# A change to a kernel

A Trainium2 kernel in raw Bass. Each change is traced through the code before it is run; then its result is given, and at the end why.

## The kernel

This version passes the check below. Parts that the changes do not touch are left out, as marked.

~~~python
import concourse.bass as bass
from concourse import mybir
from contextlib import ExitStack
import numpy as np
fp32 = mybir.dt.float32
bf16 = mybir.dt.bfloat16
i32 = mybir.dt.int32
ALU = mybir.AluOpType
ACT = mybir.ActivationFunctionType
AX = mybir.AxisListType
P = 128
N_NODES = 6250
# ... lines 13 to 15 left out
TILES = 1568
# ... lines 17 to 25 left out
VW = 8
EP = 16
EPOCHS = TILES // EP
MASK_PARTS = 4
MASK_TILES = EP // MASK_PARTS
BLOCKS = -(-TILES // P)
SRC_BUCKETS = -(-N_NODES // P)
GROUP_ROWS = 512
GROUP_UNROLL = 16
GROUP_ROUNDS = -(-((N_EDGES + SRC_BUCKETS * (GROUP_ROWS - 1)) // GROUP_ROWS) // GROUP_UNROLL)
GROUPS_MAX = GROUP_ROUNDS * GROUP_UNROLL
TRASH = GROUPS_MAX * GROUP_ROWS
MSG = 162
# ... lines 39 to 47 stand in the diff
LAST_QUAD = N_EDGES // QUAD_EDGES
NODE_BUCKETS = -(-N_NODES // 32)
# ... lines 50 to 52 left out
class Grouping:
    def __init__(self, name, shift, by_tile):
        self.name, self.shift, self.by_tile = name, shift, by_tile
        self.width = 1 << shift
        self.buckets = -(-N_NODES // self.width)
        self.step = SPAN // self.width
        self.tiles = -(-N_EDGES // P)
        self.tile_cols = -(-(self.tiles + ROUND) // P)
        most = self.tiles + self.buckets // self.step if by_tile else self.buckets + N_EDGES // P
        self.visits = -(-most // ROUND) * ROUND
        self.cols = -(-self.visits // P)
class Rank:
# ... lines 65 to 70 left out
def alloc_rank(ctx, nc, g, banks, counts_only, stage="", beside=None, room=None):
    R = Rank()
    def sb(n, s, d=fp32):
        return ctx.enter_context(nc.sbuf_tensor(f"{stage}{g.name}_{n}", s, d))
    def sem(n):
        return nc.alloc_semaphore(name=f"{stage}{g.name}_{n}")
    R.digits = beside.digits if beside else sb("digits", [P, 2, TILES], bf16)
    R.onehot_hi = sb("onehot_hi", [P, 2, GROUPS, HI], bf16)
    R.onehot_lo = sb("onehot_lo", [P, 2, GROUPS, LO], bf16)
    R.by_group = sb("by_group", [P, Q, LO])
    R.small = sb("small", [P, 16, LO]) if room is None else room(16 * LO).rearrange("p (a l) -> p a l", l=LO)
    R.small_i = sb("small_i", [P, 2, LO], i32)
    row = P * g.tile_cols if g.by_tile else g.buckets
    R.vb_row = sb("vb_row", [P, row + 1])
    R.s_row = sb("s_row", [P, g.buckets])
    R.ds_row = sb("ds_row", [P, row])
    R.mask = sb("mask", [P, row])
    R.junk = sb("junk", [P, row])
    R.ones = sb("ones", [P, row])
    R.vtab = sb("vtab", [P, 4, g.cols])
    R.vtab_i = sb("vtab_i", [P, g.cols], i32)
    if not counts_only:
        R.digit_i = beside.digit_i if beside else sb("digit_i", [P, TILES], i32)
        R.hi_t = sb("hi_t", [P, Q, P], bf16)
        R.hi_t32 = sb("hi_t32", [P, Q, P])
        R.earlier = sb("earlier", [P, GROUPS, P], bf16)
        R.count = sb("count", [P, Q, 4, LO]) if room is None else room(Q * 4 * LO).rearrange("p (q g l) -> p q g l", q=Q, g=4)
        R.fresh = sb("fresh", [P, Q, 4, LO]) if room is None else room(Q * 4 * LO).rearrange("p (q g l) -> p q g l", q=Q, g=4)
        R.picked = sb("picked", [P, GROUPS, LO]) if room is None else room(GROUPS * LO).rearrange("p (g l) -> p g l", l=LO)
        R.pos_f = sb("pos_f", [P, TILES]) if room is None else room(TILES)
        R.ps_t, R.ps_eq, R.ps_g, R.ps_h, R.ps_s = banks
    if g.by_tile:
        R.tile_last = sb("tile_last", [P, g.tile_cols])
        R.last_row = sb("last_row", [P, row + 1])
        R.steps_i = sb("steps_i", [P, row], i32)
    R.s_onehot_ready = sem("onehot_ready")
    R.s_onehot_counted = sem("onehot_counted")
    R.s_counted = sem("counted")
    R.s_sums_ready = sem("sums_ready")
    R.s_sums_done = sem("sums_done")
    R.s_hi_t_ps = sem("hi_t_ps")
    R.s_hi_t_ready = sem("hi_t_ready")
    R.s_eq_ps = sem("eq_ps")
    R.s_earlier_ready = sem("earlier_ready")
    R.s_hist_ps = sem("hist_ps")
    R.s_count_ready = sem("count_ready")
    R.s_rank_ps = sem("rank_ps")
    R.s_rank_read = sem("rank_read")
    R.s_dve = sem("dve")
    R.s_digits = sem("digits")
    R.s_tables_ready = sem("tables_ready")
    R.s_tables_out = sem("tables_out")
    R.s_rows_in = sem("rows_in")
    R.s_visits_ready = sem("visits_ready")
    R.s_visits_out = sem("visits_out")
# ... lines 126 to 137 left out
        last = nc.vector.tensor_tensor(
            tile[:, par, :, :], R.digits[:, d, bass.ds(step * GROUPS, GROUPS)].unsqueeze(2).broadcast_to([P, GROUPS, size]),
            C["iota"][:, 0:size].unsqueeze(1).broadcast_to([P, GROUPS, size]), ALU.is_equal)
# ... lines 141 to 143 left out
def rank_counts(nc, R, par, start, stop):
    for q in range(Q):
        hi, lo = (tile[:, par, 4 * q:4 * q + 4, :].rearrange("p g k -> p (g k)") for tile in (R.onehot_hi, R.onehot_lo))
        last = nc.tensor.matmul(R.ps_h[:, q, :, :], hi, lo, start=start and q == 0, stop=stop and q == Q - 1)
    return last
def rank_vector(nc, dve, g, R, C, node, s_node, rounds, counting=True, placing=True):
    done = [0]
    def link(ins):
        done[0] += 1
        ins.then_inc(R.s_dve, 1)
        dve.wait_ge(R.s_dve, done[0])
# ... lines 155 to 166 left out
    small = R.small
# ... lines 168 to 198 left out
    def places():
        first = done[0]
        per_step = 2
        for par in range(2):
            onehots(par, par).then_inc(R.s_onehot_ready, 1)
        def place(step, par):
            base = step * per_step + first
            dve.wait_ge(R.s_hist_ps, step + 1)
            nc.vector.tensor_tensor(R.fresh[:, :, :, :], R.ps_h[:, :, :, :], own, ALU.mult).then_inc(R.s_dve, 1)
            dve.wait_ge(R.s_rank_ps, step + 1)
            nc.vector.tensor_tensor(R.picked[:, :, :], R.ps_g[:, :, :], R.onehot_lo[:, par, :, :], ALU.mult).then_inc(R.s_dve, 1)
            dve.wait_ge(R.s_dve, base + 1)
            nc.vector.tensor_tensor(R.count[:, :, :, :], R.count[:, :, :, :], R.fresh[:, :, :, :], ALU.add).then_inc(R.s_count_ready, 1)
            dve.wait_ge(R.s_dve, base + 2)
            nc.vector.tensor_reduce(R.pos_f[:, bass.ds(step * GROUPS, GROUPS)], R.picked[:, :, :], AX.X, ALU.add).then_inc(R.s_rank_read, 1)
        with dve.Fori(0, STEPS // 2 - 1) as t:
            for par in range(2):
                place(t * 2 + par, par)
                onehots(t * 2 + par + 2, par).then_inc(R.s_onehot_ready, 1)
        for par in range(2):
            place(STEPS - 2 + par, par)
        done[0] = first + per_step * STEPS
# ... lines 221 to 223 left out
        link(nc.vector.tensor_tensor_reduce(out=R.junk[:, 0:n], in0=R.mask[:, 0:n], in1=values, scale=1.0, scalar=0.0,
                                            op0=ALU.mult, op1=ALU.add, accum_out=out))
    def visits_by_tile():
        tiles = P * g.tile_cols
        vb, ds = R.vb_row[:, 0:tiles], R.ds_row[:, :]
# ... lines 229 to 273 left out
        link(nc.vector.tensor_tensor_reduce(out=R.junk[:, :], in0=R.mask[:, :], in1=ones, scale=1.0, scalar=0.0,
                                            op0=ALU.mult, op1=ALU.add, accum_out=R.vtab[:, 0, c:c + 1]))
        link(nc.vector.tensor_tensor_reduce(out=R.junk[:, :], in0=R.mask[:, :], in1=R.ds_row[:, :], scale=1.0, scalar=0.0,
                                            op0=ALU.mult, op1=ALU.add, accum_out=R.vtab[:, 1, c:c + 1]))
# ... lines 278 to 281 left out
def rank_tensor(nc, pe, g, R, C, counting=True, placing=True):
# ... lines 283 to 330 left out
    def places():
        for par in range(2):
            step(par, par, par == 0)
        with pe.Fori(1, STEPS // 2) as t:
            for par in range(2):
                step(t * 2 + par, par, False)
    if placing:
        places()
def rank_scalar(nc, act, g, R, C, D, placing=True):
# ... lines 340 to 348 left out
    def places():
        for s in range(2):
            step(s, s == 0)
        with act.Fori(1, STEPS // 2) as t:
            for par in range(2):
                step(t * 2 + par, False)
# ... lines 355 to 380 left out
def rank_constants(groupings):
    k = np.arange(P)
    gp, hi = k // 32, k % 32
    out = {
        "iota": np.tile(np.arange(P, dtype=np.float32), (P, 1)),
# ... lines 386 to 407 left out
class Scatter:
    def __init__(self, ctx, nc, s_begun, name, width, at):
        self.name, self.width = name, width
        self.stage = at.rearrange("p (r k w) -> p r k w", r=2, k=CHUNK)
        self.place = ctx.enter_context(nc.sbuf_tensor(f"{name}_place", [P, 2, CHUNK], i32))
        self.s_in = [nc.alloc_semaphore(name=f"{name}_in{r}") for r in range(2)]
        self.s_out = [nc.alloc_semaphore(name=f"{name}_out{r}") for r in range(2)]
        self.s_begun = s_begun
        self.s_staged = nc.alloc_semaphore(name=f"{name}_staged")
def load_attributes(engine, S, parts, t, r, size=CHUNK):
    for dram, at in parts:
# ... lines 419 to 433 left out
        at = bass.ds(c * CHUNK, CHUNK)
# ... lines 435 to 450 left out
def load_rank_constants(nc, ctx, sem, A, ident, ident16, iota, first, stage=""):
    G0, G1 = A["groupings"]
    def sb(n, s, d=fp32):
        return ctx.enter_context(nc.sbuf_tensor(stage + n, s, d))
# ... lines 455 to 479 left out
def gnn_kernel(nc, A, out, scratch):
# ... lines 481 to 493 left out
    with outer:
# ... lines 495 to 498 left out
        def sem_in(ctx, stage=""):
            return lambda n: ctx.enter_context(nc.semaphore(stage + n))
        sb = sb_in(outer)
# ... lines 502 to 504 left out
        s_begun = sem_in(outer)("begun")
        ident = sb("ident", [P, P])
        ident16 = sb("ident16", [P, P], bf16)
        iota = sb("iota", [P, P])
# ... lines 509 to 524 left out
        with nc.cleanup_on_exit(), ExitStack() as ctx:
# ... lines 526 to 528 left out
            C, load_constants, make_constants = load_rank_constants(nc, ctx, sem, A, ident, ident16, iota, True)
            rel_row = sb("rel_row", [P, 2, EP * P], mybir.dt.uint8)
# ... lines 531 to 537 stand in the diff
            xw = sb("xw", [P, 2, D0])
            w_xy = sb("w_xy", [P, 768])
            w_z = sb("w_z", [2 * NV, 768])
            xz = sb("xz", [2 * NV, P])
            nat = sb("nat", [P, EP, 4 * 32])
# ... lines 543 to 546 left out
            stage = sb("stage", [P, 2, EP, MSG])
# ... lines 548 to 561 left out
            def load_attributes(sp, n):
                for q in range(4):
                    sp.dma_start(nat[32 * q:32 * q + 32, :, :], attributes[:, bass.ds(n * EP, EP), :]).then_inc(s_nat, 16)
            def load_rows(sp, n, r):
                flat = rel_rows[bass.ds(n * EP, EP), :].rearrange("(o t) e -> o (t e)", o=1)
                sp.dma_start(rel_row[:, r, :], flat.broadcast_to([P, EP * P])).then_inc(s_rows[r], 16)
            def fill(engine, k, s_done=s_filled):
                row = engine.value_load(fill_i[0:1, k:k + 1], min_val=0, max_val=(GROUPS_MAX - 1) * GROUP_ROWS)
                engine.dma_start(msgs[bass.ds(row, GROUP_ROWS), :].rearrange("(p h j) w -> p h (j w)", p=P, h=2),
                                 zeros[:, :].unsqueeze(1).broadcast_to([P, 2, 2 * MSG])).then_inc(s_done, 16)
# ... lines 572 to 591 left out
            def keep(r, bank, at, size, c, b, factor):
                nc.scalar.activation(by_node[:, r, c, b], bank[:, at:at + size].rearrange("p (b c) -> p c b", b=8), ACT.Copy, scale=factor).then_inc(s_ev, 1)
# ... lines 594 to 605 left out
            def pick(n, r):
                at = neg_at[:, bass.ds(n * EP, EP)].unsqueeze(2).broadcast_to([P, EP, VW])
                offset = iota[:, 0:VW].unsqueeze(1).broadcast_to([P, EP, VW])
                nc.vector.scalar_tensor_tensor(sel[:, r, :].rearrange("p (k v) -> p k v", v=VW), at, node_no[:, 0:1], offset,
                                               ALU.add, ALU.is_equal).then_inc(s_sel, 1)
            with ExitStack() as pro:
# ... lines 612 to 618 left out
                local_t = sb("local_t", [P, BLOCKS, P], bf16)
                in_t = sb("in_t", [P, 3, BLOCKS, P], bf16)
# ... lines 621 to 628 stand in the diff
                before = sb("before", [P, P])
                first_i = sb("first_i", [1, TILES], i32)
                first_f = sb("first_f", [1, EPOCHS, EP])
                neg_f = first_f
                base_f = sb("base_f", [1, EPOCHS])
                small = sb("small", [P, 8, SRC_BUCKETS])
                small_i = sb("small_i", [P, 2, SRC_BUCKETS], i32)
                fill_i = sb("fill_i", [1, SRC_BUCKETS], i32)
# ... lines 637 to 639 left out
                end_col = sb("end_col", [SRC_BUCKETS, 1])
                group_f = spent[0:1, GROUPS_MAX:3 * GROUPS_MAX].rearrange("o (a n) -> o a n", a=2)
                ps_x = ps("ps_x", [P, 4, 512])
# ... lines 643 to 652 left out
                s_bucket_ps, s_local_ps, s_bucket, s_local = (sem(n) for n in ("bucket_ps", "local_ps", "bucket", "local"))
                s_rel, s_rel_u8 = sem("rel"), sem("rel_u8")
                s_base, s_neg, s_neg_ps, s_neg_at = (sem(n) for n in ("base", "neg", "neg_ps", "neg_at"))
                s_small, s_sums_ps, s_ends = (sem(n) for n in ("small", "sums_ps", "ends"))
                s_off, s_eq, s_run, s_took = (sem(n) for n in ("off", "eq", "run", "took"))
                s_end_ps, s_end, s_past, s_group_ps, s_group = (sem(n) for n in ("end_ps", "end", "past", "group_ps", "group"))
                with nc.Block() as block:
                    @block.sync
                    def _(sp):
# ... lines 662 to 668 left out
                        sp.dma_start(before[:, :], A["before"]).then_inc(s_made, 16)
# ... lines 670 to 713 left out
                    def _(dve):
                        nc.vector.memset(w_z[NV:2 * NV, :], 0.0).then_inc(s_zero, 1)
                        nc.vector.memset(xz[NV:2 * NV, :], 0.0).then_inc(s_zero, 1)
                        nc.vector.memset(ones16[:, :], 1.0).then_inc(s_made, 16)
                        nc.vector.memset(one[:, :], 1.0).then_inc(s_made, 16)
                        nc.vector.memset(all_ones[:, :], 1.0).then_inc(s_made, 16)
                        nc.vector.memset(pos_f[:, 0:TILES - PAD_TILES], 0.0).then_inc(s_made, 16)
# ... lines 721 to 735 left out
                        nc.vector.scalar_tensor_tensor(rel[:, :, :], dst_t[:, :, :], float(N_NODES - 1), first[:, :].unsqueeze(2).broadcast_to([P, BLOCKS, P]),
                                                       ALU.min, ALU.subtract).then_inc(s_rel, 1)
                        done = [0]
                        def link(ins):
                            done[0] += 1
                            ins.then_inc(s_small, 1)
                            dve.wait_ge(s_small, done[0])
                        dve.wait_ge(s_counted, SRC_BUCKETS)
                        link(nc.vector.tensor_copy(small[:, 0, :], ps_n[:, 0:SRC_BUCKETS]))
                        dve.wait_ge(s_sums_ps, 1)
                        link(nc.vector.tensor_copy(small[:, 1:3, :], ps_n[:, 64:64 + 2 * SRC_BUCKETS].rearrange("p (a k) -> p a k", a=2)))
# ... lines 747 to 749 left out
                        link(nc.vector.tensor_scalar(small[:, 4, :], small_i[:, 1, :], 1.0, None, ALU.max))
# ... lines 751 to 757 stand in the diff
                        dve.wait_ge(s_bucket, 1)
# ... lines 759 to 777 stand in the diff
                            if u:
                                take(u - 1)
                            if u == UNITS:
# ... lines 781 to 785 left out
                        nc.vector.tensor_copy(end_col[:, :], ps_n[0:SRC_BUCKETS, 200:201]).then_inc(s_end, 1)
                        dve.wait_ge(s_end, 1)
                        nc.vector.tensor_scalar(past[0:SRC_BUCKETS, :], group_no[0:SRC_BUCKETS, :], end_col[:, 0:1], None, ALU.is_ge).then_inc(s_past, 1)
                        nc.vector.tensor_scalar(group_f[0:1, 1, :], group_no[0:1, :], small[0:1, 5, SRC_BUCKETS - 1:SRC_BUCKETS], None, ALU.is_ge).then_inc(s_group, 1)
                        nc.vector.tensor_scalar(small[0:1, 7, 1:2], small[0:1, 5, SRC_BUCKETS - 1:SRC_BUCKETS], -1.0, None, ALU.add).then_inc(s_group, 1)
# ... lines 791 to 798 left out
                        nc.vector.tensor_scalar(small[0:1, 7, 2:3], small[0:1, 5, SRC_BUCKETS - 1:SRC_BUCKETS], float(GROUP_UNROLL - 1), None, ALU.add).then_inc(s_group, 1)
# ... lines 800 to 804 left out
                    def _(act):
                        act.wait_ge(s_bucket_ps, 1)
                        nc.scalar.copy(bucket[:, :], ps_x[:, :, :].rearrange("p a b -> p (a b)")[:, 0:TILES]).then_inc(s_bucket, 1)
# ... lines 808 to 810 left out
                        def find(c):
                            if c:
# ... lines 813 to 819 stand in the diff
                            find(c)
                        act.wait_ge(s_local_ps, 1)
                        nc.scalar.copy(loc[:, :], ps_x[:, :, :].rearrange("p a b -> p (a b)")[:, 0:TILES]).then_inc(s_local, 1)
# ... lines 823 to 827 left out
                        def node_offsets(c):
                            act.wait_ge(s_neg_ps, c + 1)
                            nc.scalar.copy(neg_at[:, c * SPANC:(c + 1) * SPANC], ps_w[:, 0:SPANC]).then_inc(s_neg_at, 1)
# ... lines 831 to 860 left out
                    def _(pe):
# ... lines 862 to 865 left out
                        for b in range(BLOCKS):
                            cols, rows = rows_of(bucket_t, b)
# ... lines 868 to 879 left out
                        for b in range(BLOCKS):
                            cols, rows = rows_of(local_t, b)
# ... lines 882 to 885 left out
                        nc.tensor.matmul(ps_n[:, 64 + SRC_BUCKETS:64 + 2 * SRC_BUCKETS], before[:, :], small[:, 0, :], start=True, stop=True).then_inc(s_sums_ps, 1)
# ... lines 887 to 894 left out
                        nc.tensor.matmul(ps_n[0:SRC_BUCKETS, 200:201], small[0:1, 5, :], one[0:1, :], start=True, stop=True).then_inc(s_end_ps, 1)
# ... lines 896 to 907 left out
                        for c in range(1, SPANS):
                            node_offsets(c)
                        pe.wait_ge(s_past, 1)
                        nc.tensor.matmul(ps_n[0:1, 0:GROUPS_MAX], one[0:SRC_BUCKETS, :], past[0:SRC_BUCKETS, :], start=True, stop=True).then_inc(s_group_ps, 1)
            with ExitStack() as main:
                sb, ps = sb_in(main), ps_in(main)
# ... lines 914 to 921 stand in the diff
                ps_m = [ps(f"ps_m{b}", [P, 512]) for b in range(4)]
# ... lines 923 to 930 stand in the diff
                BANKS = len(ps_m)
                ps_xt = ps_m[0][:, 2 * D0:2 * D0 + P]
                ps_xz = ps_m[1][0:NV, 2 * D0:2 * D0 + P]
                PAIRS0 = EP // 2
# ... lines 935 to 952 left out
                with nc.Block(no_gpsimd_drain=True) as block:
                    @block.sync
                    def _(sp):
# ... lines 956 to 968 left out
                        for flat, tile, s_free, s_in in ((A["src"], nat, s_flip, s_src_q), (A["dst"], flipped, s_mask, s_dst_q)):
                            flat = flat.rearrange("p t -> (p t)")
                            to = quads(tile)
                            sp.wait_ge(s_free, EPOCHS)
                            sp.dma_start(to[:, 0:QB, :], flat[0:QB * P * QUAD_EDGES].rearrange("(b p e) -> p b e", p=P, e=QUAD_EDGES)).then_inc(s_in, 16)
                            sp.dma_start(to[0:QR, QB, :], flat[QB * P * QUAD_EDGES:].rearrange("(p e) -> p e", e=QUAD_EDGES)).then_inc(s_in, 16)
                        sp.wait_ge(s_filled, 16 * (SRC_BUCKETS - len(FILLS_POOL)))
                    @block.gpsimd
                    def _(pool):
                        def scatter(t, r, first=False, last=False):
                            n = t * 2 + r
                            if not first:
                                pool.wait_ge(s_out[r], t * (16 * EP))
                                pool.sem_inc(s_begun, 1)
                            pool.wait_ge(s_place, n + 1)
                            pool.wait_ge(s_loc, n + 1)
                            for g in range(PAIRS0):
# ... lines 986 to 992 left out
                                pool.sem_inc(s_begun, 1)
# ... lines 994 to 996 left out
                        pool.wait_ge(s_filled, 16 * (SRC_BUCKETS - len(FILLS_POOL)))
# ... lines 998 to 1000 left out
                        with pool.Fori(1, EPOCHS // 2 - 1) as t:
                            for r in range(2):
                                scatter(t, r)
                        for r in range(2):
                            scatter(EPOCHS // 2 - 1, r, last=r == 1)
                        for r in range(2):
                            pool.wait_ge(s_out[r], 16 * EP * (EPOCHS // 2))
                    @block.vector
                    def _(dve):
# ... lines 1010 to 1058 stand in the diff
                            if not first:
                                dve.wait_ge(s_mask, n)
# ... lines 1061 to 1066 left out
                            for part in range(MASK_PARTS):
                                cols = slice(part * MASK_TILES * P, (part + 1) * MASK_TILES * P)
                                for half in range(2):
                                    last = nc.vector.scalar_tensor_tensor(turned[:, r, half, cols], rel_row[:, r, cols], quarter[:, half:half + 1], flat[:, cols],
                                                                          ALU.is_equal, ALU.mult)
                            last.then_inc(s_mask, 1)
                        def products(t, r):
                            n = t * 2 + r
                            for c, ready in ((S_, 6), (X_, YEV), (slice(NV + NS, D0), YEV)):
# ... lines 1076 to 1081 left out
                        def quad_tables():
                            links = [0]
                            def link(ins):
                                links[0] += 1
                                ins.then_inc(s_quad, 1)
                                dve.wait_ge(s_quad, links[0])
# ... lines 1088 to 1090 left out
                            dve.wait_ge(s_attr, EPOCHS * 3)
# ... lines 1092 to 1140 left out
                            nc.vector.tensor_scalar(split_q[:, 1, :], ps_at[:, 0:QUADS], row_no[:, 0:1], None, ALU.is_gt)
                        for r in range(2):
# ... lines 1143 to 1163 stand in the diff
                    def _(act):
                        def turn_xt():
# ... lines 1166 to 1170 left out
                            act.wait_ge(s_attr, n * 3 - 3)
                            keep_first(r, ps_y)
# ... lines 1173 to 1191 stand in the diff
                                turn_xt()
                            if g == 1 and ahead:
                                turn_xz()
                            nc.scalar.copy(stage[:, r, 2 * g:2 * g + 2, 0:D0], ps_m[g % BANKS][:, 0:2 * D0].rearrange("p (k c) -> p k c", k=2)).then_inc(s_mev, 1)
                        def epoch(t, r, counted, first=False, last=False, span=None):
                            n = t * 2 + r
                            if not first:
                                act.wait_ge(s_out[r], t * (16 * EP))
                            nc.scalar.copy(stage[:, r, :, D0 + 1], loc[:, bass.ds(n * EP, EP)]).then_inc(s_loc, 1)
                            if counted is not None:
                                act.wait_ge(s_kept, counted)
                            nc.scalar.copy(place[:, r, :], pos_f[:, bass.ds(n * EP, EP)]).then_inc(s_place, 1)
# ... lines 1204 to 1210 stand in the diff
                                message(n, r, g, not last)
# ... lines 1212 to 1235 stand in the diff
                                act.wait_ge(s_quad_ps, c * (QB + 1) + b + 1)
                                nc.scalar.copy(table[:, b * P:b * P + rows, :].rearrange("p j v -> p v j"),
                                               ps_m[b][:, :].rearrange("p (v j) -> p v j", v=QUAD)[:, :, 0:rows]).then_inc(s_tabs, 1)
                    @block.tensor
                    def _(pe):
# ... lines 1241 to 1267 left out
                        def epoch(t, r, ahead=True):
                            n = t * 2 + r
                            for g in range(4):
                                messages(t, r, g, ahead)
                            if ahead:
                                step_a(n + 2)
                            for g in range(4, PAIRS0):
                                messages(t, r, g, ahead)
                            if ahead:
                                step_bc(n + 2)
# ... lines 1278 to 1474 left out
                def link(ins):
                    done[0] += 1
                    ins.then_inc(s_dve, 1)
                    dve.wait_ge(s_dve, done[0])
# ... lines 1479 to 1846 left out
        with ExitStack() as ctx:
# ... lines 1848 to 1864 left out
            def cols(i):
                return slice(i * P, i * P + P)
            with nc.Block() as block:
# ... lines 1868 to 1911 left out
                def _(act):
# ... lines 1913 to 1922 left out
                    def scaled(i):
# ... lines 1924 to 1926 left out
                        nc.scalar.activation(out_fs[:, i % FB, :, :], ps_fs[i % TB][:, 0:2 * D0].rearrange("p (c d) -> p c d", c=2), ACT.Copy,
                                             scale=vec[:, i:i + 1]).then_inc(s_fs, 1)
# ... lines 1929 to 1970 left out
        def edge_records(ctx, sem):
# ... lines 1972 to 2004 left out
            s_run = sem("run")
# ... lines 2006 to 2057 left out
            def vector(dve):
# ... lines 2059 to 2099 left out
                def running(k, par, at, first=False):
                    if at == 0 and not first:
                        dve.wait_ge(s_st[par], (k - par) * (STORED // 2))
                    if at % 2 == 0:
                        dve.wait_ge(s_m, k * PAIRS + at // 2 + 1)
                    no = k * BATCH1 + at
                    before = run[:, par, at - 1, :] if at else run[:, 1 - par, BATCH1 - 1, :]
                    if not (first and k == 0 and at == 0):
                        dve.wait_ge(s_run, no)
                    v = at % 2
                    nc.vector.scalar_tensor_tensor(run[:, par, at, :], before, same[:, bass.ds(no, 1)],
                                                   ps_m[:, at // 2 % 2, v * W1_:(v + 1) * W1_], ALU.mult, ALU.add).then_inc(s_run, 1)
# ... lines 2112 to 2192 left out
            def tensor(pe):
# ... lines 2194 to 2241 left out
                def batch(t, h, first=0, last=0):
                    k, before = t * AHEAD + h, (h - 1) % AHEAD
# ... lines 2244 to 2299 left out
            s_last = sem("last")
# ... lines 2301 to 2950 left out
def kernel(**inputs):
# ... lines 2952 to 2957 left out
    cols = _vectors_by_component(32)
# ... lines 2959 to 3010 left out
    S = {"rec0": scratch("rec0", (SLOTS, 34)), "rec1": scratch("rec1", (SLOTS, 22)), "f": scratch("f", (NODE_ROWS, 160)),
         "base": scratch("base", (NODE_ROWS, 160)), "sums": scratch("sums", (G1.visits, P, 161)), "tables0": tables(G0), "tables1": tables(G1)}
# ... lines 3013 to 3019 left out
~~~

## The check

Each version is built for the chip and then run in the instruction-level simulator with its race detector on. The run must end, and the outputs must be finite and agree with the reference within bounds. A version can fail by a data race, a semaphore race, a deadlock, NaN or inf, wrong values, a read of memory that it has not written, or a refusal by the build. The simulator fills memory that was never written with NaN and refuses most reads of bytes that still belong to an earlier tile.

## Change 1, to the kernel above

~~~diff
--- before.py
+++ after.py
@@ -39,9 +39,26 @@
 PAD_TILES = TILES - N_EDGES // P
 SPANS = 7
 SPANC = TILES // SPANS
-SPAN_PAIRS = SPANC // (2 * EP)
-UNITS = SRC_BUCKETS // SPAN_PAIRS
-FIRST_UNITS = (UNITS + 1) // 2
+UNITS = 7
+class SpanRank:
+    def __init__(self, pairs, start, next_pairs, before):
+        self.pairs, self.start = pairs, start
+        self.units = -(-SRC_BUCKETS // pairs)
+        self.first_units = (self.units + 1) // 2
+        self.cols = next_pairs * 2 * EP
+        self.offset = before - start * self.units
+    def halves(self, r):
+        return range(0, self.first_units) if r == 0 else range(self.first_units, self.units)
+    def before(self, t):
+        return t * self.units + self.offset
+FIRST_PAIRS, SECOND_PAIRS, SPAN_PAIRS = 3, 4, 7
+FIRSTC = FIRST_PAIRS * 2 * EP
+RANK0 = SpanRank(FIRST_PAIRS, 0, SECOND_PAIRS, 0)
+RANK1 = SpanRank(SECOND_PAIRS, FIRST_PAIRS, SPAN_PAIRS, FIRST_PAIRS * RANK0.units)
+RANK2 = SpanRank(SPAN_PAIRS, FIRST_PAIRS + SECOND_PAIRS, SPAN_PAIRS, FIRST_PAIRS * RANK0.units + SECOND_PAIRS * RANK1.units)
+LAST_START = EPOCHS // 2 - SPAN_PAIRS
+RANK_COLS = max(R.pairs * R.units for R in (RANK0, RANK1, RANK2))
+EQ_COLS = max(R.units * R.cols for R in (RANK0, RANK1, RANK2))
 QUAD = 4
 QUADS = TILES // QUAD
 QUAD_EDGES = QUAD * P
@@ -531,7 +548,7 @@
             pos_f = sb("pos_f", [P, TILES])
             loc = sb("loc", [P, TILES], bf16)
             bucket = sb("bucket", [P, TILES], bf16)
-            next_place = sb("next_place", [P, SRC_BUCKETS])
+            next_place = sb("next_place", [P, RANK_COLS])
             base_i = sb("base_i", [1, EPOCHS], i32)
             neg_at = sb("neg_at", [P, TILES + 2 * EP], bf16)
             zeros = sb("zeros", [P, 2 * MSG])
@@ -621,8 +638,8 @@
                 rel = sb("rel", [P, BLOCKS, P], mybir.dt.uint8)
                 first = sb("first", [P, BLOCKS])
                 rel_u8 = sb("rel_u8", [P, BLOCKS, P], mybir.dt.uint8)
-                off = sb("off", [P, UNITS, SPANC], bf16)
-                eq = sb("eq", [P, SRC_BUCKETS, SPANC], bf16)
+                off = sb("off", [P, UNITS, FIRSTC], bf16)
+                eq = sb("eq", [P, SRC_BUCKETS, FIRSTC], bf16)
                 ones16 = sb("ones16", [P, SPANC], bf16)
                 one = sb("one", [P, 1])
                 all_ones = sb("all_ones", [P, P])
@@ -751,7 +768,8 @@
                         link(nc.vector.tensor_tensor_scan(small[:, 5, :], ones16[:, 0:SRC_BUCKETS], small[:, 4, :], 0.0, ALU.mult, ALU.add))
                         link(nc.vector.tensor_tensor(small[:, 6, :], small[:, 5, :], small[:, 4, :], ALU.subtract))
                         link(nc.vector.scalar_tensor_tensor(small[:, 6, :], small[:, 6, :], float(GROUP_ROWS), small[:, 2, :], ALU.mult, ALU.add))
-                        link(nc.vector.tensor_scalar(next_place[:, :], small[:, 6, :], -1.0, None, ALU.add))
+                        link(nc.vector.memset(next_place[:, SRC_BUCKETS:], 0.0))
+                        link(nc.vector.tensor_scalar(next_place[:, 0:SRC_BUCKETS], small[:, 6, :], -1.0, None, ALU.add))
                         link(nc.vector.tensor_scalar(small[0:1, 7, :], small[0:1, 5, :], float(GROUP_ROWS), -float(GROUP_ROWS), ALU.mult, ALU.add))
                         nc.vector.tensor_copy(fill_i[:, :], small[0:1, 7, :]).then_inc(s_ends, 1)
                         dve.wait_ge(s_made, 16 * 9)
@@ -759,19 +777,19 @@
                         dve.wait_ge(s_local, 1)
                         bits = eq[:, :, :].bitcast(mybir.dt.uint16)
                         def running(u):
-                            return ps_x[:, u % 4 // 2, u % 2 * 256:u % 2 * 256 + SPANC]
+                            return ps_x[:, u % 4 // 2, u % 2 * 256:u % 2 * 256 + FIRSTC]
                         def count(u):
                             if u >= 4:
                                 dve.wait_ge(s_took, 2 * (u - 4) + 2)
                             if u % UNITS == 0:
                                 dve.wait_ge(s_eq, u // UNITS + 1)
-                            nc.vector.tensor_tensor_scan(running(u), ones16[:, :], eq[:, u, :], next_place[:, u:u + 1], ALU.mult, ALU.add).then_inc(s_run, 1)
+                            nc.vector.tensor_tensor_scan(running(u), ones16[:, 0:FIRSTC], eq[:, u, :], next_place[:, u:u + 1], ALU.mult, ALU.add).then_inc(s_run, 1)
                         def take(u):
                             dve.wait_ge(s_run, u + 1)
                             if u:
                                 dve.wait_ge(s_took, 2 * u - 1)
-                            nc.vector.copy_predicated(pos_f[:, 0:SPANC], bits[:, u, :], running(u)).then_inc(s_took, 1)
-                            nc.vector.tensor_copy(next_place[:, u:u + 1], running(u)[:, SPANC - 1:SPANC]).then_inc(s_took, 1)
+                            nc.vector.copy_predicated(pos_f[:, 0:FIRSTC], bits[:, u, :], running(u)).then_inc(s_took, 1)
+                            nc.vector.tensor_copy(next_place[:, u:u + 1], running(u)[:, FIRSTC - 1:FIRSTC]).then_inc(s_took, 1)
                         for u in range(SRC_BUCKETS + 1):
                             if u < SRC_BUCKETS:
                                 count(u)
@@ -813,7 +831,7 @@
                                 act.wait_ge(s_eq, c)
                             for u in range(UNITS):
                                 k = c * UNITS + u
-                                nc.scalar.activation(off[:, u, :], bucket[:, 0:SPANC], ACT.Abs, bias=iota[:, k:k + 1], scale=-1.0).then_inc(s_off, 1)
+                                nc.scalar.activation(off[:, u, :], bucket[:, 0:FIRSTC], ACT.Abs, bias=iota[:, k:k + 1], scale=-1.0).then_inc(s_off, 1)
                             act.wait_ge(s_off, (c + 1) * UNITS)
                             nc.scalar.activation(eq[:, c * UNITS:(c + 1) * UNITS, :], off[:, :, :], ACT.Relu, bias=1.0, scale=-1.0).then_inc(s_eq, 1)
                         for c in range(2):
@@ -914,8 +932,7 @@
                 by_attr = sb("by_attr", [P, 2, EP, D0, 2])
                 flipped = sb("flipped", [P, EP * 4, 32])
                 turned = sb("turned", [P, 2, 2, EP * P])
-                eq = sb("eq2", [P, UNITS, SPANC], bf16)
-                off = sb("off2", [P, FIRST_UNITS, SPANC], bf16)
+                eq = sb("eq2", [P, EQ_COLS], bf16)
                 found = sb("found", [P, SPANC])
                 place = sb("place", [P, 2, EP], i32)
                 ps_y = [ps(f"ps_y{b}", [P, 512]) for b in range(3)]
@@ -923,8 +940,8 @@
                 ps_at = ps("ps_at", [P, 512])
                 s_ones, s_eq, s_run, s_took, s_next = (sem(n) for n in ("ones2", "eq2", "run2", "took2", "next2"))
                 s_fresh, s_kept, s_off = sem("fresh2"), sem("kept2"), sem("off2")
-                def unit_parts(r):
-                    return range(0, FIRST_UNITS) if r == 0 else range(FIRST_UNITS, UNITS)
+                def eq_of(R):
+                    return eq[:, 0:R.units * R.cols].rearrange("p (u c) -> p u c", c=R.cols)
                 s_mask, s_flip, s_attr = sem("mask"), sem("flip"), sem("attr")
                 s_msg, s_mev, s_loc, s_place = sem("msg"), sem("mev"), sem("loc"), sem("place")
                 s_out = [sem(f"out{r}") for r in range(2)]
@@ -1010,49 +1027,50 @@
                         dve.wait_ge(s_set, 64)
                         ps_one = ps_at[:, 0:1]
                         ps_run = ps_at[:, 512 - 2 * SPANC:512].rearrange("p (a c) -> p a c", a=2)
-                        bits = eq[:, :, :].bitcast(mybir.dt.uint16)
                         nc.vector.memset(ps_one, 1.0).then_inc(s_ones, 1)
                         nc.vector.memset(found[:, :], 0.0).then_inc(s_ones, 1)
                         dve.wait_ge(s_ones, 2)
-                        def places(t, at, key, fresh, s, lo, hi):
+                        def places(R, t, at, key, fresh, s, r):
+                            lo, hi = R.halves(r).start, R.halves(r).stop
+                            eq_r, before = eq_of(R), R.before(t)
+                            bits = eq_r.bitcast(mybir.dt.uint16)
+                            first = isinstance(t, int) and t == 0
                             def count(i):
-                                if i == 0 and at is not None:
-                                    dve.wait_ge(s_took, t * UNITS)
-                                    dve.wait_ge(s_next, t * UNITS)
+                                if i == 0 and not first:
+                                    dve.wait_ge(s_took, before)
+                                    dve.wait_ge(s_next, before)
                                     dve.wait_ge(s_kept, t)
-                                elif i > 1 or (i and at is not None):
-                                    dve.wait_ge(s_took, t * UNITS + (i - 1))
-                                    dve.wait_ge(s_next, t * UNITS + (i - 1))
-                                if i in (0, FIRST_UNITS):
+                                elif i > 1 or (i and not first):
+                                    dve.wait_ge(s_took, before + (i - 1))
+                                    dve.wait_ge(s_next, before + (i - 1))
+                                if i in (0, R.first_units):
                                     dve.wait_ge(s_eq, t * 2 + (1 if i == 0 else 2))
-                                nc.vector.tensor_tensor_scan(ps_run[:, i % 2, :], ps_one.broadcast_to([P, SPANC]), eq[:, i, :],
+                                nc.vector.tensor_tensor_scan(ps_run[:, i % 2, 0:R.cols], ps_one.broadcast_to([P, R.cols]), eq_r[:, i, :],
                                                              next_place[:, bass.ds(key + i, 1)], ALU.mult, ALU.add).then_inc(s_run, 1)
                             def take(i):
                                 if i:
-                                    dve.wait_ge(s_took, t * UNITS + i)
-                                dve.wait_ge(s_run, t * UNITS + (i + 1))
+                                    dve.wait_ge(s_took, before + i)
+                                dve.wait_ge(s_run, before + (i + 1))
                                 dve.sem_inc(s_begun, 1)
-                                nc.vector.copy_predicated(found[:, :], bits[:, i, :], ps_run[:, i % 2, :]).then_inc(s_took, 1)
-                                nc.vector.tensor_copy(next_place[:, bass.ds(key + i, 1)], ps_run[:, i % 2, SPANC - 1:SPANC]).then_inc(s_next, 1)
-                            cols = slice(SPANC, 2 * SPANC) if at is None else bass.ds(at, SPANC)
+                                nc.vector.copy_predicated(found[:, 0:R.cols], bits[:, i, :], ps_run[:, i % 2, 0:R.cols]).then_inc(s_took, 1)
+                                nc.vector.tensor_copy(next_place[:, bass.ds(key + i, 1)], ps_run[:, i % 2, R.cols - 1:R.cols]).then_inc(s_next, 1)
                             if fresh and lo == 0:
-                                if at is not None:
+                                if not first:
                                     dve.wait_ge(s_kept, t)
                                 nc.vector.tensor_copy(found[:, SPANC - PAD_TILES:], pad_place[:, :]).then_inc(s_fresh, 1)
-                                if s is None:
-                                    dve.wait_ge(s_fresh, 1)
-                                else:
-                                    dve.wait_ge(s_fresh, s + 1)
+                                dve.wait_ge(s_fresh, s + 1)
+                                if not first:
                                     dve.sem_inc(s_begun, 1)
                             for i in range(lo, hi + 1):
                                 if i < hi:
                                     count(i)
                                 if i > lo:
                                     take(i - 1)
-                            if hi == UNITS:
-                                dve.wait_ge(s_took, t * UNITS + UNITS)
+                            if r:
+                                dve.wait_ge(s_took, before + R.units)
                                 dve.sem_inc(s_begun, 1)
-                                nc.vector.tensor_copy(pos_f[:, cols], found[:, :]).then_inc(s_kept, 1)
+                                cols = slice(at, at + R.cols) if isinstance(at, int) else bass.ds(at, R.cols)
+                                nc.vector.tensor_copy(pos_f[:, cols], found[:, 0:R.cols]).then_inc(s_kept, 1)
                         def masks(t, r, first=False):
                             n = t * 2 + r
                             dve.wait_ge(s_nat, n * 64 + 64)
@@ -1143,21 +1161,26 @@
                             masks(0, r, r == 0)
                             products(0, r)
                             select(1, r)
-                        places(0, None, 0, True, None, 0, UNITS)
-                        def pair(t, *span):
+                        for r in range(2):
+                            places(RANK0, 0, FIRSTC, 0, True, 0, r)
+                        def pair(t, *rank):
                             for r in range(2):
                                 masks(t, r)
                                 products(t, r)
                                 select(t + 1, r)
-                                if span:
-                                    places(t, *span, *((FIRST_UNITS, UNITS) if r else (0, FIRST_UNITS)))
-                        with dve.Fori(1, SPAN_PAIRS) as c:
-                            pair(c, SPANC, c * UNITS, False, None)
-                        with dve.Fori(1, SPANS - 1) as s:
-                            pair(s * SPAN_PAIRS, (s + 1) * SPANC, 0, True, s)
+                                if rank:
+                                    R, *where = rank
+                                    places(R, t, *where, r)
+                        with dve.Fori(1, RANK0.pairs) as c:
+                            pair(c, RANK0, FIRSTC, c * RANK0.units, False, None)
+                        pair(RANK1.start, RANK1, RANK2.start * 2 * EP, 0, True, 1)
+                        with dve.Fori(1, RANK1.pairs) as c:
+                            pair(c + RANK1.start, RANK1, RANK2.start * 2 * EP, c * RANK1.units, False, None)
+                        with dve.Fori(2, SPANS) as s:
+                            pair(s * SPAN_PAIRS - SPAN_PAIRS, RANK2, s * SPANC, 0, True, s)
                             with dve.Fori(1, SPAN_PAIRS) as c:
-                                pair(s * SPAN_PAIRS + c, (s + 1) * SPANC, c * UNITS, False, None)
-                        with dve.Fori((SPANS - 1) * SPAN_PAIRS, EPOCHS // 2) as t:
+                                pair(s * SPAN_PAIRS - SPAN_PAIRS + c, RANK2, s * SPANC, c * RANK2.units, False, None)
+                        with dve.Fori(LAST_START, EPOCHS // 2) as t:
                             pair(t)
                         quad_tables()
                     @block.scalar
@@ -1173,19 +1196,22 @@
                         def keep_bc(n, r):
                             act.wait_ge(s_y, n * 2 + 2)
                             keep_rest(r, ps_y)
-                        def find(t, r, at, key):
-                            units = unit_parts(r)
-                            cols = slice(SPANC, 2 * SPANC) if at is None else bass.ds(at, SPANC)
-                            if at is not None or r:
+                        def find(R, t, r, at, key, left=None):
+                            units, eq_r, before = R.halves(r), eq_of(R), R.before(t)
+                            cols = slice(at, at + R.cols) if isinstance(at, int) else bass.ds(at, R.cols)
+                            first = isinstance(t, int) and t == 0
+                            if not first:
+                                L = left or R
+                                act.wait_ge(s_took, before + (0 if r else L.first_units - L.units))
+                                act.sem_inc(s_begun, 1)
+                            if not first or r:
                                 act.wait_ge(s_eq, t * 2 + r)
                                 act.sem_inc(s_begun, 1)
                             for i in units:
-                                nc.scalar.activation(off[:, i - units.start, :], bucket[:, cols], ACT.Abs, bias=iota[:, bass.ds(key + i, 1)], scale=-1.0).then_inc(s_off, 1)
-                            act.wait_ge(s_off, t * UNITS + units.stop)
-                            if at is not None:
-                                act.wait_ge(s_took, t * UNITS + (units.stop - UNITS))
+                                nc.scalar.activation(eq_r[:, i, :], bucket[:, cols], ACT.Abs, bias=iota[:, bass.ds(key + i, 1)], scale=-1.0).then_inc(s_off, 1)
+                            act.wait_ge(s_off, before + units.stop)
                             act.sem_inc(s_begun, 1)
-                            nc.scalar.activation(eq[:, units.start:units.stop, :], off[:, 0:len(units), :], ACT.Relu, bias=1.0, scale=-1.0).then_inc(s_eq, 1)
+                            nc.scalar.activation(eq_r[:, units.start:units.stop, :], eq_r[:, units.start:units.stop, :], ACT.Relu, bias=1.0, scale=-1.0).then_inc(s_eq, 1)
                         def message(n, r, g, ahead):
                             act.wait_ge(s_msg, n * PAIRS0 + (PAIRS0 + g + 1))
                             if g == 0 and ahead:
@@ -1204,7 +1230,8 @@
                             for g in range(4):
                                 message(n, r, g, not last)
                             if span:
-                                find(t + 1, r, *span)
+                                R, *where = span
+                                find(R, t + 1, r, *where)
                             if not last:
                                 keep_a(n + 2, r)
                             for g in range(4, PAIRS0):
@@ -1212,24 +1239,30 @@
                             if not last:
                                 keep_bc(n + 2, r)
                         for r in range(2):
-                            find(0, r, None, 0)
+                            find(RANK0, 0, r, FIRSTC, 0)
                         for r in range(2):
-                            epoch(0, r, None, first=True, span=(SPANC, UNITS))
+                            epoch(0, r, None, first=True, span=(RANK0, FIRSTC, RANK0.units))
                         def pair(t, span=None):
                             for r in range(2):
                                 epoch(t, r, t, span=span)
-                        with act.Fori(2, SPAN_PAIRS) as c:
-                            pair(c - 1, (SPANC, c * UNITS))
-                        with act.Fori(1, SPANS - 1) as s:
-                            pair(s * SPAN_PAIRS - 1, ((s + 1) * SPANC, 0))
+                        with act.Fori(2, RANK0.pairs) as c:
+                            pair(c - 1, (RANK0, FIRSTC, c * RANK0.units))
+                        pair(RANK1.start - 1, (RANK1, RANK2.start * 2 * EP, 0, RANK0))
+                        with act.Fori(1, RANK1.pairs) as c:
+                            pair(c + (RANK1.start - 1), (RANK1, RANK2.start * 2 * EP, c * RANK1.units))
+                        pair(RANK2.start - 1, (RANK2, 2 * SPANC, 0, RANK1))
+                        with act.Fori(1, SPAN_PAIRS) as c:
+                            pair(c + (RANK2.start - 1), (RANK2, 2 * SPANC, c * RANK2.units))
+                        with act.Fori(3, SPANS) as s:
+                            pair(s * SPAN_PAIRS - (SPAN_PAIRS + 1), (RANK2, s * SPANC, 0))
                             with act.Fori(1, SPAN_PAIRS) as c:
-                                pair(s * SPAN_PAIRS + c - 1, ((s + 1) * SPANC, c * UNITS))
-                        pair((SPANS - 1) * SPAN_PAIRS - 1)
-                        with act.Fori((SPANS - 1) * SPAN_PAIRS, EPOCHS // 2 - 1) as t:
+                                pair(s * SPAN_PAIRS - (SPAN_PAIRS + 1) + c, (RANK2, s * SPANC, c * RANK2.units))
+                        pair(LAST_START - 1)
+                        with act.Fori(LAST_START, EPOCHS // 2 - 1) as t:
                             for r in range(2):
-                                epoch(t, r, (SPANS - 1) * SPAN_PAIRS)
+                                epoch(t, r, LAST_START)
                         for r in range(2):
-                            epoch(EPOCHS // 2 - 1, r, (SPANS - 1) * SPAN_PAIRS, last=True)
+                            epoch(EPOCHS // 2 - 1, r, LAST_START, last=True)
                         for c, table in enumerate((src_q, dst_q)):
                             for b in range(QB + 1):
                                 rows = P if b < QB else QR
~~~

### Trace

1. Hunks in order.
- Constants: `UNITS = 7`, class `SpanRank`, RANK0/1/2, `LAST_START`, `RANK_COLS`, `EQ_COLS`.
- `next_place` becomes `[P, RANK_COLS]`.
- Prologue `off` and `eq` narrow from SPANC to FIRSTC.
- Prologue DVE: a memset of the `next_place` tail, and scans and takes over FIRSTC columns.
- Prologue ACT: `bucket[:, 0:FIRSTC]`.
- Main buffers: `eq2` becomes flat `[P, EQ_COLS]`, `off2` goes, and `eq_of(R)` gives a view per rank.
- DVE `places`: parametrised by R, with counts from `R.before(t)`; s_took, s_next, s_run, s_kept, s_fresh, s_eq.
- DVE loops: three rank phases.
- ACT `find`: Abs straight into eq, Relu in place, the s_took wait moved ahead, `left` added.
- ACT loops: the same phases, with `LAST_START` as the final s_kept count.

2. Constants. SRC_BUCKETS = ceil(6250/128) = 49, EPOCHS = 98, SPANC = 224, FIRSTC = 96.
- RANK0: 3 pairs, start 0, units 17, first_units 9, cols 4*32 = 128, offset 0.
- RANK1: 4 pairs, start 3, units 13, first_units 7, cols 224, offset 51-39 = 12, so before(3) = 51.
- RANK2: units 7, first_units 4, cols 224, offset 103-49 = 54, so before(7) = 103.
- LAST_START = 42, RANK_COLS = max(51, 52, 49) = 52, EQ_COLS = max(2176, 2912, 1568) = 2912.

UNITS = 7 equals the old 49//7, so the prologue's seven rounds of seven units still cover 49 buckets.

3. Column coverage. The prologue ranks tiles 0..95 (pairs 0-2). RANK0 in pairs 0-2 ranks 96..223 (pairs 3-6). RANK1 in pairs 3-6 ranks 224..447. RANK2 with s = 2 starts at t = 7 and ranks 448..671; s = 6 runs t = 35..41 and ranks 1344..1567. There is no gap or overlap.

4. Are keys 49..51 harmful? RANK0's last pair uses keys 34..50 and RANK1's uses 39..51. `next_place[:, SRC_BUCKETS:]` is memset to zero before use and iota has 128 columns. The pads are tiles from `TILES - PAD_TILES`, at the end of the last span, which RANK2 ranks with exactly 49 keys. A real edge's bucket is at most 48, so no match arises in tiles 96..447. Closed.

5. DVE counts. At t = 0 the first half counts units 0..8 after s_eq 1, and the second counts 9..16 after s_eq 2. Unit i waits for s_took and s_next at i-1, which frees PSUM slot i%2. At t = 3, `before` is 51 = 3*17; s_kept is waited at 3, one increment per pair. At t = 7, 51+52 = 103. s_fresh is waited at s+1 for s = 0, 1, 2..6, and seven fresh writes match. ACT's `counted` = t: pair 3 needs the three RANK0 copies, and the tail needs 42, which is the total. These counts close.

6. Inside one rank: does Abs into eq overwrite units DVE still reads? `act.wait_ge(s_took, before + (0 if r else L.first_units - L.units))`. For RANK0 at t = 1, r = 0: 17-8 = 9, so units 0..8 of pair 0 are taken, and those are the units written. For r = 1: 17, so all are taken. Scan i precedes take i through s_run. Relu in place follows `act.wait_ge(s_off, before + units.stop)`. Closed. The wait moved only past Abs instructions, which no other engine awaits, so no cycle is added.

7. Rank change RANK0 to RANK1, at `pair(RANK1.start - 1, (RANK1, RANK2.start * 2 * EP, 0, RANK0))`: epoch (2, 0) calls find(RANK1, 3, 0, 224, 0, RANK0). Its wait is 51 + 9 - 17 = 43, that is 34 + 9: units 0..8 of RANK0's pair 2 are taken.
- RANK0's view of eq: unit i at elements 128*i. The first half is 0..1151 and the second (units 9..16) is 1152..2175.
- RANK1's view: unit i at 224*i. Its first half (units 0..6) is 0..1567.

So units 5 (1120..1343) and 6 (1344..1567) overwrite elements 1152..1567, which hold RANK0 units 9, 10, 11 and the first quarter of unit 12. Those belong to the second half of pair 2, which takes 44 to 51 cover. The wait of 43 does not cover them.

8. Does something else order those reads first? DVE reads them in `places(R, t, *where, r)` at t = 2, r = 1, after `masks(2, 1)`, `products(2, 1)` and `select(3, 1)`. On ACT, before the Abs:
- `act.wait_ge(s_kept, counted)` with counted = 2 covers pairs 0 and 1 only.
- `act.wait_ge(s_eq, 6)` is met by ACT's own Relu.
- The s_msg waits in `message(4, 0, g)` concern epoch 4's products on PE. The PE lines that raise s_msg are left out, but printed PE `epoch` issues messages for n = 4 ahead of those for n = 5, and DVE writes epoch 5's masks and products before the places in question.
- s_out concerns earlier scatters.

None of these printed waits implies a take of unit 9 or later in pair 2. In the other direction, DVE's count(9) waits for s_eq >= 6, which was already reached in epoch (1, 1); it does not hold ACT back. The read by `tensor_tensor_scan` and `copy_predicated` on VectorE and the Abs write on ScalarE are thus unordered. The Trainium skill's architecture page says engines run independently and only semaphores order them.

9. Rank change RANK1 to RANK2: the wait is 103 + 7 - 13 = 97 = 90 + 7. RANK2's first half spans 0..895 and its whole view 0..1567. RANK1's first half spans 0..1567, so only taken units are overwritten. r = 1 waits for 103. This transition closes; only the first one has the mismatch.

10. Remaining places. `found[:, SPANC - PAD_TILES:]` lies outside RANK0's 0:128 and is harmless. ps_run slices of 128 or 224 stay inside the 448-element window. pos_f writes (96..223 in pairs 0-2) are disjoint from ACT's reads (0..95). Main SBUF changes by 5824 - 3136 - 1792 = +896 bytes plus 12 for next_place; the total cannot be formed. The bitcast keeps the 2-byte element size.

11. Weighing: the counts, coverage and operands close. The overlap in step 7 is a write-after-read with no ordering between ACT and DVE, met at pair 2. The race detector should report it before any resulting wrong position reaches an output; wrong values would be the secondary outcome. The forecast is a data race on `eq2`.

Verdict before the run: it fails with a data race (chance of passing: 5 in 100).

### Result

The version failed with a data race.

~~~text
RaceCondition: Single-core race (core 0)
READ(eq2) without proper synchronization with prior op WRITE(eq2) which is Activation instruction #254, but this READ is only synchronized with Activation instructions through #240.
Prior Instruction I-4681 : ACT Activation out=[dt.bfloat16@eq2_set+1120:[[2912, 128], [1, 224]]] in=[dt.bfloat16@bucket_set+224:[[1568, 128], [1, 224]], dt.float32@iota_set+5:[[128, 128], [1, 1]], -1, 0] func=ActivationFunctionType.Abs  update:S[off2]++1
Current Instruction I-3198 : DVE TensorScalarPtr out=[dt.float32@ps_at_set+288:[[512, 128], [1, 128]]] in=[dt.float32@ps_at_set:[[512, 128], [0, 128]], dt.float32@next_place_set:R[DVE_tmp_3201][[52, 128], [1, 1]], dt.bfloat16@eq2_set+1152:[[2912, 128], [1, 128]]] op0=AluOpType.mult reverse0=False op1=AluOpType.add reverse1=False apply_transpose=False is_tensor_scalar_addr=False is_scalar_tensor_tensor=True is_tensor_tensor_scan=True negate_second_output=False  update:S[run2]++1
~~~

## Trying a fix

Step 7 found it: `eq2_set+1120` is RANK1's unit 5, written by the Abs; `eq2_set+1152` is RANK0's unit 9, scanned unsynchronized. The views need an offset so RANK1's first half meets only RANK0's first half; a longer `s_took` wait would stall ScalarE on VectorE's second half.

~~~diff
--- before.py
+++ after.py
@@ -942,5 +942,6 @@
                 s_fresh, s_kept, s_off = sem("fresh2"), sem("kept2"), sem("off2")
                 def eq_of(R):
-                    return eq[:, 0:R.units * R.cols].rearrange("p (u c) -> p u c", c=R.cols)
+                    lead = EQ_COLS - R.units * R.cols if R is RANK0 else 0
+                    return eq[:, lead:lead + R.units * R.cols].rearrange("p (u c) -> p u c", c=R.cols)
                 s_mask, s_flip, s_attr = sem("mask"), sem("flip"), sem("attr")
                 s_msg, s_mev, s_loc, s_place = sem("msg"), sem("mev"), sem("loc"), sem("place")
~~~

RANK0 now starts at 2912 - 2176 = 736, so its second half is 1888..2911. RANK1's first half, 0..1567, meets only units 0..6, which the wait for 43 covers; its second half waits for 51. RANK2 still starts at 0 and meets only RANK1's first half. No wait, count or allocation changes, so no new deadlock or space risk arises. The remaining risk is a later fault that this race hid, in the rank loops or values. Chance of passing: 88 in 100.

The patched version passed the check.

The run confirms that the offset view removes the race and that no other fault shows in the check; nothing was run on a chip. The patch cures the fault: the wait for 43 now covers all that RANK1's first half overwrites, with no order added and no overlap given up. The exception `R is RANK0` is tied to these three ranks: other pair counts would need the ranges recounted. No other printed place needs mending.

## Why change 1 failed

A count of takes protects only the bytes of the units counted, so that wait, or another order, must cover every unit that lies under a write. Before the change every span used one unit width and one split at `FIRST_UNITS`, so a half never crossed into the other.

The architecture page states that engines run in parallel unless a semaphore orders them, so a chip could likewise scan overwritten flags; not run.

The trace in hindsight. The forecast was right, and step 7 decided it. Step 8 rests partly on left-out PE lines for `s_msg`; the result settles that nothing there orders this pair. Step 6 says that the `s_took` wait moved only past Abs instructions; it also moved past the `s_eq` and `s_off` waits, which ScalarE's own printed instructions meet, so its conclusion holds. Step 10 puts the `found` tail outside RANK0's columns, which needs PAD_TILES at most 96; N_EDGES is not printed. Step 9's transition holds by arithmetic, and the patched version leaves it as it was, since RANK1 and RANK2 still start at 0.

No second fault was named, and the patched version's run showed none.

To carry over. When one buffer is re-viewed with different unit widths, offsets or splits and its reuse is guarded by a count of consumed units, convert both views to element ranges at each switch and check that the awaited count, or another order, covers the reads of every element overwritten.
